# A change to a kernel

A Trainium2 kernel in Tile for eight cores. Each change is traced through the code before it is run; then its result is given, and at the end why.

## The inputs

From the reference program:

~~~python
kernel_name = 'mk_xattn_ffn_d1_seqx_r2_04179d'
~~~

The reference program's inputs, by name, type and shape, before any split over the cores:

~~~text
x: bfloat16 [16, 256, 2048]
ctx_4096: bfloat16 [16, 256, 2048]
L0_xattn_Wq: bfloat16 [512, 256]
L0_xattn_Wk: bfloat16 [512, 256]
L0_xattn_Wv: bfloat16 [512, 256]
L0_xattn_Wo: bfloat16 [256, 512]
L0_xattn_bo: bfloat16 [256]
L0_xattn_g: bfloat16 [1, 256, 1]
L0_ffn_W_res: bfloat16 [16, 2048]
L0_ffn_W_pre: bfloat16 [4, 2048]
L0_ffn_W_post: bfloat16 [4, 2048]
L0_ffn_H_res_base: bfloat16 [4, 4]
L0_ffn_H_pre_base: bfloat16 [4]
L0_ffn_H_post_base: bfloat16 [4]
L0_ffn_gate: bfloat16 [1]
L0_ffn_W_branch: bfloat16 [512, 512]
~~~

## The kernel

This version passes the check below.

~~~python
from concourse import bass, mybir
from concourse.libnrt import PhysicalAddress, get_dma_mask_from_physical, logical_to_physical_core_id
BF = mybir.dt.bfloat16
F32 = mybir.dt.float32
ET = mybir.EngineType
ALU = mybir.AluOpType
AX = mybir.AxisListType
AF = mybir.ActivationFunctionType
NB = 2
N = 2048
C = 256
HID = 512
ITERS = 50
def input_shard_spec():
    d = ("core_a", "core_b", "hbm")
    return {"x": (d, None, None), "ctx_4096": (d, None, None)}
class K:
    def __init__(self, tc, ins, outs, pools):
        self.tc, self.nc, self.ins, self.out = tc, tc.nc, ins, outs[0]
        self.cp, self.wp, self.ps, self.dp = pools
    def const(self, shape, dt, name):
        return self.cp.tile(shape, dt, name=name)
    def w(self, shape, dt, tag, bufs=1):
        return self.wp.tile(shape, dt, name=tag, tag=tag, bufs=bufs)
    def big(self):
        return self.ps.tile([128, 1024], F32, name="big", tag="big", bufs=2)
    def tr(self):
        return self.ps.tile([128, 1024], BF, name="tr", tag="tr", bufs=2)
    def sm(self):
        return self.ps.tile([128, 512], F32, name="sm", tag="sm", bufs=2)
    def loads(self):
        nc, ins = self.nc, self.ins
        I = lambda k: (lambda h: h[tuple([slice(None)] * len(h.shape))])(ins["L0_xattn_" + k])
        F = lambda k: (lambda h: h[tuple([slice(None)] * len(h.shape))])(ins["L0_ffn_" + k])
        self.ident = self.const([128, 128], BF, "ident")
        nc.gpsimd.memset(self.ident[:], 1.0)
        nc.gpsimd.affine_select(out=self.ident[:], in_=self.ident[:], pattern=[[-1, 128]],
                                compare_op=ALU.is_equal, fill=0.0, base=0, channel_multiplier=1)
        self.ind = self.const([128, 2], BF, "ind")
        nc.gpsimd.memset(self.ind[:], 0.0)
        nc.gpsimd.memset(self.ind[0:64, 0:1], 1.0)
        nc.gpsimd.memset(self.ind[64:128, 1:2], 1.0)
        self.ones = self.const([128, 128], BF, "ones")
        nc.gpsimd.memset(self.ones[:], 1.0)
        self.eps5 = self.const([128, 1], F32, "eps5")
        nc.gpsimd.memset(self.eps5[:], 1e-5)
        self.epsr = self.const([128, 1], F32, "epsr")
        nc.gpsimd.memset(self.epsr[:], 1.1920929e-07)
        self.sb20 = self.const([128, 1], F32, "sb20")
        nc.gpsimd.memset(self.sb20[:], 10.0 * 0.6931471805599453)
        self.x = [self.const([128, 2, N], BF, f"x{b}") for b in range(NB)]
        self.cx = [self.w([128, 2, N], BF, "cx", 2) for b in range(NB)]
        self.raw = {}
        def wl(k):
            self.raw[k] = self.w([128, 4, 256], BF, "raw" + k)
            nc.sync.dma_start(out=self.raw[k][:], in_=I(k).rearrange("(a p) c -> p a c", p=128))
        def lx(b):
            for ct in range(2):
                nc.sync.dma_start(out=self.x[b][:, ct, :], in_=ins["x"][b, ct * 128:(ct + 1) * 128, :])
        def lc(b):
            for h in range(4):
                nc.sync.dma_start(out=self.cx[b][:, :, h * 512:(h + 1) * 512],
                                  in_=ins["ctx_4096"][b, :, h * 512:(h + 1) * 512].rearrange("(a p) n -> p a n", p=128))
        wl("Wk")
        lc(0)
        lx(0)
        wl("Wq")
        wl("Wv")
        self.rawWo = self.w([128, 2, 512], BF, "rawWo")
        nc.sync.dma_start(out=self.rawWo[:], in_=I("Wo").rearrange("(a p) c -> p a c", p=128))
        lx(1)
        lc(1)
        self.bo = self.w([128, C], BF, "bo")
        nc.sync.dma_start(out=self.bo[:], in_=I("bo").unsqueeze(0).to_broadcast([128, C]))
        gr = self.w([128, 2], BF, "gr")
        for ct in range(2):
            nc.sync.dma_start(out=gr[:, ct:ct + 1], in_=I("g")[0, ct * 128:(ct + 1) * 128, :])
        self.g16 = self.const([128, 2], F32, "g16")
        nc.vector.tensor_scalar(out=self.g16[:], in0=gr[:], scalar1=16.0, scalar2=None, op0=ALU.mult)
        self.bo8 = self.const([128, C], F32, "bo8")
        nc.vector.tensor_scalar(out=self.bo8[:], in0=self.bo[:], scalar1=0.125, scalar2=None, op0=ALU.mult)
        self.w24 = self.w([24, N], BF, "D", 2)
        nc.sync.dma_start(out=self.w24[0:16, :], in_=F("W_res")[:, :])
        nc.sync.dma_start(out=self.w24[16:20, :], in_=F("W_pre")[:, :])
        nc.sync.dma_start(out=self.w24[20:24, :], in_=F("W_post")[:, :])
        base = self.w([128, 24], BF, "base")
        nc.sync.dma_start(out=base[:, 0:16], in_=F("H_res_base").rearrange("a b -> (a b)").unsqueeze(0).to_broadcast([128, 16]))
        nc.sync.dma_start(out=base[:, 16:20], in_=F("H_pre_base").unsqueeze(0).to_broadcast([128, 4]))
        nc.sync.dma_start(out=base[:, 20:24], in_=F("H_post_base").unsqueeze(0).to_broadcast([128, 4]))
        self.base = self.const([128, 24], F32, "basef")
        nc.vector.tensor_copy(out=self.base[:], in_=base[:])
        gt = self.w([128, 1], BF, "gt")
        nc.sync.dma_start(out=gt[:], in_=F("gate").unsqueeze(0).to_broadcast([128, 1]))
        self.Wb = self.const([128, 4, 512], BF, "Wb")
        nc.sync.dma_start(out=self.Wb[:], in_=F("W_branch").rearrange("(a p) c -> p a c", p=128))
        ga = self.w([128, 4], F32, "ga")
        nc.vector.tensor_scalar(out=ga[:, 3:4], in0=gt[:], scalar1=-1.0, scalar2=None, op0=ALU.mult)
        nc.vector.tensor_tensor(out=ga[:, 0:1], in0=ga[:, 3:4], in1=gt[:], op=ALU.min)
        nc.scalar.activation(out=ga[:, 1:2], in_=ga[:, 0:1], func=AF.Exp)
        nc.vector.tensor_scalar(out=ga[:, 2:3], in0=ga[:, 1:2], scalar1=1.0, scalar2=None, op0=ALU.add)
        rs = self.w([128, 2], F32, "gars")
        nc.vector.reciprocal(out=rs[:, 0:1], in_=ga[:, 2:3])
        nc.vector.tensor_scalar(out=rs[:, 1:2], in0=rs[:, 0:1], scalar1=-1.0, scalar2=1.0, op0=ALU.mult, op1=ALU.add)
        neg = self.w([128, 1], F32, "ganeg")
        nc.vector.tensor_scalar(out=neg[:], in0=gt[:], scalar1=0.0, scalar2=None, op0=ALU.is_lt)
        dlt = self.w([128, 1], F32, "gadl")
        nc.vector.tensor_tensor(out=dlt[:], in0=rs[:, 1:2], in1=rs[:, 0:1], op=ALU.subtract)
        self.gv = self.const([128, 2], F32, "gv")
        nc.vector.scalar_tensor_tensor(out=self.gv[:, 0:1], in0=dlt[:], scalar=neg[:, 0:1], in1=rs[:, 0:1], op0=ALU.mult, op1=ALU.add)
        nc.vector.tensor_scalar(out=self.gv[:, 1:2], in0=self.gv[:, 0:1], scalar1=-1.0, scalar2=1.0, op0=ALU.mult, op1=ALU.add)
        self.eye = self.const([128, 16], F32, "eye")
        nc.gpsimd.memset(self.eye[:], 0.0)
        for i in range(4):
            nc.gpsimd.memset(self.eye[:, 5 * i:5 * i + 1], 1.0)
    def prep(self, k, eng):
        nc = self.nc
        T = self.const([128, 2, 512], BF, k + "T")
        t = self.tr()
        for ct in range(2):
            for a in range(4):
                nc.tensor.transpose(t[:, ct * 512 + a * 128: ct * 512 + a * 128 + 128],
                                    self.raw[k][:, a, ct * 128:(ct + 1) * 128], self.ident[:])
        if eng == "v":
            nc.vector.tensor_copy(out=T[:].rearrange("p a c -> p (a c)"), in_=t[:])
        else:
            nc.scalar.copy(T[:].rearrange("p a c -> p (a c)"), t[:])
        return T
    def prep2(self):
        nc = self.nc
        self.WoT = self.const([128, 4, 256], BF, "WoT")
        t = self.tr()
        for h in range(4):
            for a in range(2):
                nc.tensor.transpose(t[:, h * 256 + a * 128: h * 256 + a * 128 + 128],
                                    self.rawWo[:, a, h * 128:(h + 1) * 128], self.ident[:])
        nc.vector.tensor_copy(out=self.WoT[:].rearrange("p a c -> p (a c)"), in_=t[:])
        self.w24T = self.const([128, 16, 25], BF, "w24T")
        nc.gpsimd.memset(self.w24T[:, :, 24:25], 1.0)
        t = self.tr()
        for nt in range(16):
            nc.tensor.transpose(t[:, nt * 24: nt * 24 + 24], self.w24[:, nt * 128:(nt + 1) * 128], self.ident[0:24, 0:24])
        nc.vector.tensor_copy(out=self.w24T[:, :, 0:24], in_=t[:, 0:384].rearrange("p (a c) -> p a c", a=16))
        s = self.sm()
        for nt in range(16):
            nc.tensor.matmul(s[:, 0:24], lhsT=self.ones[:], rhs=self.w24T[:, nt, 0:24], start=nt == 0, stop=nt == 15)
        self.wsum = self.const([128, 24], F32, "wsum")
        nc.vector.tensor_copy(out=self.wsum[:], in_=s[:, 0:24])
    def stats(self, src, tag):
        nc = self.nc
        st = self.w([128, 4, 6], F32, "st", 2)
        for j in range(4):
            nc.vector.bn_stats(out=st[:, j, :], in_=src[:, j * 512:(j + 1) * 512])
        mv = self.w([128, 2], F32, tag, 2)
        nc.vector.bn_aggr(out=mv[:], in_=st[:])
        return mv
    def ln1(self, b):
        nc = self.nc
        self.xh[b] = self.w([128, 2, N], BF, "xh", 1)
        for ct in range(2):
            mv = self.stats(self.x[b][:, ct, :], f"mv1_{ct}")
            r = self.w([128, 2], F32, f"r1_{ct}", 2)
            nc.scalar.activation(out=r[:, 0:1], in_=mv[:, 1:2], func=AF.Ln, bias=self.eps5[:])
            nc.scalar.activation(out=r[:, 1:2], in_=r[:, 0:1], func=AF.Exp, scale=-0.5)
            nc.vector.tensor_scalar(out=self.xh[b][:, ct, :], in0=self.x[b][:, ct, :], scalar1=mv[:, 0:1], scalar2=r[:, 1:2],
                                    op0=ALU.subtract, op1=ALU.mult)
    def kphase(self, b):
        nc = self.nc
        cx = self.cx[b]
        ek = self.w([128, 16, 512], BF, "ek", 1)
        cT = self.w([128, 16, 257], BF, "cT", 1)
        nc.gpsimd.memset(cT[:, :, 256:257], 1.0)
        for nb in range(4):
            for h in range(2):
                p = self.big()
                for q in range(2):
                    nt = nb * 4 + h * 2 + q
                    for ct in range(2):
                        nc.tensor.matmul(p[:, q * 512:(q + 1) * 512], lhsT=cx[:, ct, nt * 128:(nt + 1) * 128],
                                         rhs=self.WkT[:, ct, :], start=ct == 0, stop=ct == 1)
                nt = nb * 4 + h * 2
                nc.scalar.activation(out=ek[:, nt:nt + 2, :].rearrange("p a c -> p (a c)"), in_=p[:], func=AF.Exp)
            t = self.tr()
            for q in range(4):
                nt = nb * 4 + q
                for ct in range(2):
                    nc.tensor.transpose(t[:, q * 256 + ct * 128: q * 256 + ct * 128 + 128],
                                        cx[:, ct, nt * 128:(nt + 1) * 128], self.ident[:])
            nc.vector.tensor_copy(out=cT[:, nb * 4:nb * 4 + 4, 0:256], in_=t[:].rearrange("p (a c) -> p a c", a=4))
        self.ek[b], self.cT[b] = ek, cT
    def qphase(self, b):
        nc = self.nc
        eq = self.w([128, 4, N], BF, "eq", 2)
        for hf in range(2):
            for ot in range(4):
                p = self.big()
                for q in range(2):
                    nb = hf * 2 + q
                    for ct in range(2):
                        nc.tensor.matmul(p[:, q * 512:(q + 1) * 512], lhsT=self.WqT[:, ct, ot * 128:(ot + 1) * 128],
                                         rhs=self.xh[b][:, ct, nb * 512:(nb + 1) * 512], start=ct == 0, stop=ct == 1)
                nc.scalar.activation(out=eq[:, ot, hf * 1024:(hf + 1) * 1024], in_=p[:], func=AF.Exp)
        self.eq[b] = eq
        s = self.sm()
        for nt in range(16):
            for ot in range(4):
                nc.tensor.matmul(s[:, nt * 8 + ot * 2: nt * 8 + ot * 2 + 2], lhsT=eq[:, ot, nt * 128:(nt + 1) * 128],
                                 rhs=self.ind[:], start=True, stop=True)
        rS = self.w([128, 8, 16], BF, "rS", 2)
        with nc.allow_low_precision(reason="bf16 softmax denominators"):
            nc.vector.reciprocal(out=rS[:].rearrange("p h a -> p a h"), in_=s[:, 0:128].rearrange("p (a h) -> p a h", a=16))
        t = self.tr()
        nc.tensor.transpose(t[:, 0:128], rS[:].rearrange("p h a -> p (h a)"), self.ident[:])
        rT = self.w([128, 128], BF, "rT", 2)
        nc.vector.tensor_copy(out=rT[:], in_=t[:, 0:128])
        d = self.dp.tile([8, N], BF, name=f"rd{b}")
        nc.sync.dma_start(out=d[:].rearrange("h (a n) -> (h a) n", a=16), in_=rT[:])
        rb = self.w([128, 4, N], BF, "rb", 1)
        for hf in range(2):
            src = d[:].rearrange("(o h) n -> h o n", h=2)[hf:hf + 1]
            nc.sync.dma_start(out=rb[hf * 64:hf * 64 + 64], in_=src.to_broadcast([64, 4, N]))
        for nb in range(4):
            sl = slice(nb * 512, nb * 512 + 512)
            nc.vector.tensor_tensor(out=eq[:, :, sl], in0=eq[:, :, sl], in1=rb[:, :, sl], op=ALU.mult)
    def gphase(self, b):
        nc = self.nc
        Gn = self.w([128, 4, 256], BF, "Gn", 1)
        rk = self.w([128, 4], F32, "rk", 2)
        for ot in range(4):
            g = self.sm()
            for nt in range(16):
                nc.tensor.matmul(g[:, 0:257], lhsT=self.ek[b][:, nt, ot * 128:(ot + 1) * 128], rhs=self.cT[b][:, nt, :],
                                 start=nt == 0, stop=nt == 15)
            nc.vector.reciprocal(out=rk[:, ot:ot + 1], in_=g[:, 256:257])
            nc.vector.tensor_scalar(out=Gn[:, ot, :], in0=g[:, 0:256], scalar1=rk[:, ot:ot + 1], scalar2=None, op0=ALU.mult)
        t = self.tr()
        for ot in range(4):
            for ct in range(2):
                nc.tensor.transpose(t[:, ct * 512 + ot * 128: ct * 512 + ot * 128 + 128], Gn[:, ot, ct * 128:(ct + 1) * 128], self.ident[:])
        GT = self.w([128, 2, 512], BF, "GT", 1)
        nc.vector.tensor_copy(out=GT[:].rearrange("p a c -> p (a c)"), in_=t[:])
        s = self.sm()
        for hp in range(4):
            for ct in range(2):
                nc.tensor.matmul(s[:, hp * 128:(hp + 1) * 128], lhsT=self.WvT[:, ct, hp * 128:(hp + 1) * 128],
                                 rhs=GT[:, ct, hp * 128:(hp + 1) * 128], start=ct == 0, stop=ct == 1)
        bd = self.bd
        sv = s[:].rearrange("p (h d) -> p h d", h=4)
        nc.vector.tensor_copy(out=bd[0:64, :, 0:64], in_=sv[0:64, :, 0:64])
        nc.vector.tensor_copy(out=bd[64:128, :, 64:128], in_=sv[64:128, :, 64:128])
        p = self.big()
        for hp in range(4):
            nc.tensor.matmul(p[:, hp * 256:(hp + 1) * 256], lhsT=bd[:, hp, :], rhs=self.WoT[:, hp, :], start=True, stop=True)
        MT = self.w([128, 4, 256], BF, "MT", 2)
        nc.vector.scalar_tensor_tensor(out=MT[:], in0=p[:].rearrange("p (h c) -> p h c", h=4), scalar=0.125,
                                       in1=self.bo8[:].unsqueeze(1).to_broadcast([128, 4, 256]), op0=ALU.mult, op1=ALU.add)
        self.MT[b] = MT
    def xw(self, b):
        nc = self.nc
        xT = self.w([128, 16, 256], BF, "xT", 1)
        for g in range(4):
            t = self.tr()
            for q in range(4):
                nt = g * 4 + q
                for ct in range(2):
                    nc.tensor.transpose(t[:, q * 256 + ct * 128: q * 256 + ct * 128 + 128], self.x[b][:, ct, nt * 128:(nt + 1) * 128], self.ident[:])
            nc.scalar.copy(xT[:, g * 4:g * 4 + 4, :].rearrange("p a c -> p (a c)"), t[:])
        s = self.sm()
        for ct in range(2):
            for nt in range(16):
                nc.tensor.matmul(s[:, ct * 25:ct * 25 + 25], lhsT=xT[:, nt, ct * 128:(ct + 1) * 128], rhs=self.w24T[:, nt, :],
                                 start=nt == 0, stop=nt == 15)
        xw = self.w([128, 2, 25], F32, "xw", 2)
        nc.vector.tensor_copy(out=xw[:].rearrange("p a c -> p (a c)"), in_=s[:, 0:50])
        self.xwv[b] = xw
    def outphase(self, b):
        nc = self.nc
        qh, MT = self.eq[b], self.MT[b]
        oT = self.w([128, 16, 256], BF, "oT", 1)
        ss = self.w([128, 16], F32, "ss", 2)
        sc = self.w([128, 16], F32, "sc", 2)
        sq = self.w([128, 256], BF, "sq", 2)
        for g in range(4):
            p = self.big()
            for q in range(4):
                nt = g * 4 + q
                for ot in range(4):
                    nc.tensor.matmul(p[:, q * 256:(q + 1) * 256], lhsT=qh[:, ot, nt * 128:(nt + 1) * 128], rhs=MT[:, ot, :],
                                     start=ot == 0, stop=ot == 3)
            for q in range(4):
                nc.scalar.activation(out=sq[:], in_=p[:, q * 256:(q + 1) * 256], func=AF.Square, accum_out=ss[:, g * 4 + q:g * 4 + q + 1])
            gs = slice(g * 4, g * 4 + 4)
            nc.vector.tensor_scalar(out=sc[:, gs], in0=ss[:, gs], scalar1=1e-24, scalar2=1048576.0, op0=ALU.max, op1=ALU.mult)
            nc.scalar.activation(out=sc[:, gs], in_=sc[:, gs], func=AF.Ln)
            nc.scalar.activation(out=sc[:, gs], in_=sc[:, gs], func=AF.Exp, scale=-0.5, bias=self.sb20[:])
            nc.vector.tensor_tensor(out=oT[:, gs, :], in0=p[:].rearrange("p (a c) -> p a c", a=4),
                                    in1=sc[:, gs].unsqueeze(2).to_broadcast([128, 4, 256]), op=ALU.mult)
        s = self.sm()
        for ct in range(2):
            for nt in range(16):
                nc.tensor.matmul(s[:, ct * 25:ct * 25 + 25], lhsT=oT[:, nt, ct * 128:(ct + 1) * 128], rhs=self.w24T[:, nt, :],
                                 start=nt == 0, stop=nt == 15)
        x1W = self.w([128, 2, 25], F32, "x1W", 2)
        for ct in range(2):
            nc.vector.scalar_tensor_tensor(out=x1W[:, ct, :], in0=s[:, ct * 25:ct * 25 + 25], scalar=self.g16[:, ct:ct + 1],
                                           in1=self.xwv[b][:, ct, :], op0=ALU.mult, op1=ALU.add)
        self.x1W[b] = x1W
        x1 = self.w([128, 2, N], BF, "x1", 2)
        nm = self.w([128, 2], F32, "nm", 2)
        nc.vector.tensor_scalar(out=nm[:], in0=x1W[:, :, 24], scalar1=-1.0 / N, scalar2=None, op0=ALU.mult)
        va = self.w([128, 2, 2], F32, "va", 2)
        sq2 = self.w([128, 1024], BF, "sq2", 1)
        self.nm[b], self.va[b] = nm, va
        for ct in range(2):
            for hf in range(2):
                t = self.tr()
                for q in range(8):
                    nc.tensor.transpose(t[:, q * 128:(q + 1) * 128], oT[:, hf * 8 + q, ct * 128:(ct + 1) * 128], self.ident[:])
                nc.vector.scalar_tensor_tensor(out=x1[:, ct, hf * 1024:(hf + 1) * 1024], in0=t[:], scalar=self.g16[:, ct:ct + 1],
                                               in1=self.x[b][:, ct, hf * 1024:(hf + 1) * 1024], op0=ALU.mult, op1=ALU.add)
                nc.scalar.activation(out=sq2[:], in_=x1[:, ct, hf * 1024:(hf + 1) * 1024], func=AF.Square, bias=nm[:, ct:ct + 1],
                                     accum_out=va[:, ct, hf:hf + 1])
        self.x1[b] = x1
    def ffn1(self, b):
        nc = self.nc
        nm, va = self.nm[b], self.va[b]
        var_ = self.w([128, 2], F32, "var", 2)
        nc.vector.tensor_reduce(out=var_[:], in_=va[:], axis=AX.X, op=ALU.add)
        nc.vector.tensor_scalar(out=var_[:], in0=var_[:], scalar1=1.0 / N, scalar2=None, op0=ALU.mult)
        var = var_[:]
        lv = self.w([128, 2], F32, "lv", 2)
        r2 = self.w([128, 2], F32, "r2", 2)
        sg = self.w([128, 2], F32, "sg", 2)
        tmp = self.w([128, 2], F32, "tmpa", 2)
        A = self.w([128, 2], F32, "Aa", 2)
        nc.scalar.activation(out=lv[:], in_=var, func=AF.Ln, bias=self.eps5[:])
        nc.scalar.activation(out=r2[:], in_=lv[:], func=AF.Exp, scale=-0.5)
        nc.scalar.activation(out=sg[:], in_=lv[:], func=AF.Exp, scale=0.5)
        nc.vector.tensor_tensor(out=tmp[:], in0=r2[:], in1=r2[:], op=ALU.mult)
        nc.vector.tensor_tensor(out=tmp[:], in0=tmp[:], in1=var, op=ALU.mult)
        nc.scalar.activation(out=tmp[:], in_=tmp[:], func=AF.Ln, bias=self.epsr[:])
        nc.scalar.activation(out=tmp[:], in_=tmp[:], func=AF.Exp, scale=-0.5)
        nc.vector.tensor_tensor(out=A[:], in0=tmp[:], in1=r2[:], op=ALU.mult)
        L = self.w([128, 2, 24], F32, "L", 2)
        for ct in range(2):
            nc.vector.scalar_tensor_tensor(out=L[:, ct, :], in0=self.wsum[:], scalar=nm[:, ct:ct + 1], in1=self.x1W[b][:, ct, 0:24], op0=ALU.mult, op1=ALU.add)
            nc.vector.scalar_tensor_tensor(out=L[:, ct, :], in0=L[:, ct, :], scalar=A[:, ct:ct + 1], in1=self.base[:], op0=ALU.mult, op1=ALU.add)
        self.L[b], self.sg[b] = L, sg
        self.r2v[b] = r2
    def ffn2(self, b):
        nc = self.nc
        x1, nm, r2, L = self.x1[b], self.nm[b], self.r2v[b], self.L[b]
        zb = self.w([128, 2], F32, "zb", 2)
        nc.vector.tensor_tensor(out=zb[:], in0=nm[:], in1=r2[:], op=ALU.mult)
        pm = self.w([128, 2], F32, "pm", 2)
        nc.vector.tensor_scalar(out=pm[:], in0=nm[:], scalar1=-1.0, scalar2=None, op0=ALU.mult)
        self.pm[b] = pm
        z = x1
        for ct in range(2):
            nc.scalar.activation(out=z[:, ct, :], in_=x1[:, ct, :], func=AF.Identity, scale=r2[:, ct:ct + 1], bias=zb[:, ct:ct + 1])
        HL = L[:, :, 16:24].rearrange("p a (k j) -> p a k j", k=2)
        mx = self.w([128, 2, 2], F32, "hmx", 2)
        H = self.w([128, 2, 2, 4], F32, "H", 2)
        nc.vector.tensor_reduce(out=mx[:], in_=HL, axis=AX.X, op=ALU.max)
        nc.vector.tensor_tensor(out=H[:], in0=HL, in1=mx[:].unsqueeze(3).to_broadcast([128, 2, 2, 4]), op=ALU.subtract)
        Hf = H[:].rearrange("p a k j -> p (a k j)")
        nc.scalar.activation(out=Hf, in_=Hf, func=AF.Exp)
        nc.vector.tensor_reduce(out=mx[:], in_=H[:], axis=AX.X, op=ALU.add)
        rc = self.w([128, 2, 2], F32, "hrc", 2)
        nc.vector.reciprocal(out=rc[:], in_=mx[:])
        nc.vector.tensor_tensor(out=H[:], in0=H[:], in1=rc[:].unsqueeze(3).to_broadcast([128, 2, 2, 4]), op=ALU.mult)
        y = self.w([128, 2, 512], BF, "y", 2)
        Dp = self.w([128, 2, 4, 128], BF, "Dp", 2)
        self.Dy[b] = self.w([128, 2, 4, 128], BF, "Dy", 2)
        for ct in range(2):
            for j in range(4):
                nc.scalar.activation(out=Dp[:, ct, j, :], in_=self.ident[:], func=AF.Copy, scale=H[:, ct, 0, j:j + 1])
            p = self.sm()
            for k in range(4):
                for j in range(4):
                    nc.tensor.matmul(p[:, k * 128:(k + 1) * 128], lhsT=z[:, ct, j * 512 + k * 128: j * 512 + k * 128 + 128],
                                     rhs=Dp[:, ct, j, :], start=j == 0, stop=j == 3)
            xp = self.w([128, 512], BF, "xp", 2)
            nc.scalar.copy(xp[:], p[:])
            p = self.sm()
            for k in range(4):
                nc.tensor.matmul(p[:], lhsT=xp[:, k * 128:(k + 1) * 128], rhs=self.Wb[:, k, :], start=k == 0, stop=k == 3)
            nc.scalar.copy(y[:, ct, :], p[:])
            for j in range(4):
                nc.scalar.activation(out=self.Dy[b][:, ct, j, :], in_=self.ident[:], func=AF.Copy, scale=H[:, ct, 1, j:j + 1])
        self.z[b], self.y[b], self.H[b] = z, y, H
    def sink(self, b):
        nc = self.nc
        L = self.L[b]
        P = self.w([128, 2, 4, 4], F32, "P", 2)
        PT = P[:].rearrange("p a i j -> p a j i")
        Z = L[:, :, 0:16].rearrange("p a (i j) -> p a i j", i=4)
        m = self.w([128, 2, 4], F32, "sm_m", 2)
        r = self.w([128, 2, 4], F32, "sm_r", 2)
        bc = lambda t: t[:].unsqueeze(3).to_broadcast([128, 2, 4, 4])
        bcT = lambda t: t[:].unsqueeze(2).to_broadcast([128, 2, 4, 4])
        fl = lambda t: t[:].rearrange("p a i j -> p (a i j)")
        E = self.w([128, 2, 4, 4], F32, "E", 2)
        nc.vector.tensor_reduce(out=m[:], in_=Z, axis=AX.X, op=ALU.max)
        nc.vector.tensor_tensor(out=P[:], in0=Z, in1=bc(m), op=ALU.subtract)
        nc.scalar.activation(out=fl(E), in_=fl(P), func=AF.Exp, scale=10.0)
        nc.vector.tensor_reduce(out=m[:], in_=E[:], axis=AX.X, op=ALU.add)
        mf = m[:].rearrange("p a i -> p (a i)")
        nc.scalar.activation(out=mf, in_=mf, func=AF.Ln)
        nc.vector.tensor_scalar(out=m[:], in0=m[:], scalar1=0.1, scalar2=None, op0=ALU.mult)
        nc.vector.tensor_tensor(out=P[:], in0=P[:], in1=bc(m), op=ALU.subtract)
        nc.vector.tensor_reduce(out=m[:], in_=PT, axis=AX.X, op=ALU.max)
        nc.vector.tensor_tensor(out=P[:], in0=P[:], in1=bcT(m), op=ALU.subtract)
        nc.scalar.activation(out=fl(P), in_=fl(P), func=AF.Exp, scale=10.0)
        for it in range(ITERS):
            if it > 0:
                nc.vector.tensor_reduce(out=m[:], in_=P[:], axis=AX.X, op=ALU.add)
                nc.vector.reciprocal(out=r[:], in_=m[:])
                nc.vector.tensor_tensor(out=P[:], in0=P[:], in1=bc(r), op=ALU.mult)
            nc.vector.tensor_reduce(out=m[:], in_=PT, axis=AX.X, op=ALU.add)
            nc.vector.reciprocal(out=r[:], in_=m[:])
            nc.vector.tensor_tensor(out=P[:], in0=P[:], in1=bcT(r), op=ALU.mult)
        cf = self.w([128, 2], F32, "cf", 2)
        nc.vector.tensor_scalar(out=cf[:], in0=self.sg[b][:], scalar1=self.gv[:, 1:2], scalar2=None, op0=ALU.add)
        Cm = self.w([128, 2, 16], F32, "Cm", 2)
        eyc = self.w([128, 2, 16], F32, "eyc", 2)
        for ct in range(2):
            nc.vector.tensor_scalar(out=eyc[:, ct, :], in0=self.eye[:], scalar1=cf[:, ct:ct + 1], scalar2=None, op0=ALU.mult)
        nc.vector.scalar_tensor_tensor(out=Cm[:], in0=P[:].rearrange("p a i j -> p a (i j)"), scalar=self.gv[:, 0:1], in1=eyc[:], op0=ALU.mult, op1=ALU.add)
        self.Cm[b] = Cm
    def mix(self, b):
        nc = self.nc
        Cm, z, y = self.Cm[b], self.z[b], self.y[b]
        for ct in range(2):
            D = self.w([128, N], BF, "D", 2)[:].rearrange("p (a c) -> p a c", a=16)
            o = self.mine[b * 2 + ct]
            for hf in range(2):
                for ij in range(hf * 8, hf * 8 + 8):
                    if b == 0 or ij % 3 == 2:
                        nc.scalar.activation(out=D[:, ij, :], in_=self.ident[:], func=AF.Copy, scale=Cm[:, ct, ij:ij + 1])
                    else:
                        nc.vector.tensor_scalar(out=D[:, ij, :], in0=self.ident[:], scalar1=Cm[:, ct, ij:ij + 1], scalar2=None, op0=ALU.mult)
                p = self.big()
                for q in range(2):
                    i = hf * 2 + q
                    nc.tensor.matmul(p[:, q * 512:(q + 1) * 512], lhsT=self.Dy[b][:, ct, i, :], rhs=y[:, ct, :], start=True, stop=False)
                    for j in range(4):
                        nc.tensor.matmul(p[:, q * 512:(q + 1) * 512], lhsT=D[:, i * 4 + j, :], rhs=z[:, ct, j * 512:(j + 1) * 512],
                                         start=False, stop=j == 3)
                if b == 0 or hf == 0:
                    nc.scalar.activation(out=o[:, hf * 1024:(hf + 1) * 1024], in_=p[:], func=AF.Identity, bias=self.pm[b][:, ct:ct + 1])
                else:
                    nc.vector.tensor_scalar(out=o[:, hf * 1024:(hf + 1) * 1024], in0=p[:], scalar1=self.pm[b][:, ct:ct + 1], scalar2=None, op0=ALU.add)
    def ship(self, cc):
        tc, nc = self.tc, self.nc
        of = self.out.rearrange("b (k p) n -> (b k) p n", p=128)
        for arm in tc.SwitchCoreId([ET.Pool, ET.SP], n=128):
            rank = arm.logical % 8
            root = logical_to_physical_core_id(arm.logical - rank, 0, trn_type="TRN2")
            pa = PhysicalAddress.from_phys(root)
            if rank == 0:
                cc.wait_entry_barrier(synchronizes=[l[:] for l in self.land])
            for t in range(4):
                if rank == 0:
                    n = 0
                    for r in range(1, 8):
                        s = logical_to_physical_core_id(arm.logical + r, 0, trn_type="TRN2")
                        n += bin(get_dma_mask_from_physical(s, root)).count("1")
                    cc.wait_inc(cc.sems[t], n, acquire=[self.land[t][:]])
                    nc.sync.dma_start(out=of[t], in_=self.mine[t])
                    for r in range(1, 8):
                        nc.sync.dma_start(out=of[4 * r + t], in_=self.land[t][r - 1])
                else:
                    mask = get_dma_mask_from_physical(arm.pa.phys, root)
                    cc.remote_dma(self.land[t][rank - 1], self.mine[t], remote_sem=cc.sems[t],
                                  pid=pa.pnc, routing_id=pa.rid, dma_engine_mask=mask)
    def build(self):
        nc, tc = self.nc, self.tc
        for a in "xh ek cT eq MT xwv x1W x1 L sg nm va pm r2v z y H Dy Cm".split():
            setattr(self, a, {})
        self.land = [self.dp.tile([7, 128, N], BF, name=f"land{t}") for t in range(4)]
        nc.scalar.preload_act_table_set("natural_log_exp_and_others")
        self.loads()
        self.bd = self.const([128, 4, 128], BF, "bd")
        nc.gpsimd.memset(self.bd[:], 0.0)
        self.WkT = self.prep("Wk", "a")
        self.kphase(0)
        self.WqT = self.prep("Wq", "v")
        self.ln1(0)
        self.qphase(0)
        self.WvT = self.prep("Wv", "v")
        self.prep2()
        self.gphase(0)
        self.ln1(1)
        self.qphase(1)
        self.xw(0)
        self.outphase(0)
        self.kphase(1)
        self.xw(1)
        self.gphase(1)
        self.outphase(1)
        self.ffn1(1)
        self.sink(1)
        self.ffn1(0)
        self.sink(0)
        self.ffn2(0)
        self.ffn2(1)
        m2 = [self.w([128, 2, N], BF, "cx", 2) for b in range(NB)]
        self.mine = [m2[t // 2][:, t % 2, :] for t in range(4)]
        with tc.collective(replica_groups=[list(range(8))], shared_outs=[l[:] for l in self.land], sems=4) as cc:
            self.mix(0)
            self.mix(1)
            self.ship(cc)
def kernel(tc, ins, outs):
    with tc.sbuf_pool(name="cp", bufs=1) as cp, tc.sbuf_pool(name="wp", bufs=1) as wp, \
            tc.psum_pool(name="ps", bufs=1) as ps, \
            tc.tile_pool(name="dp", bufs=1, space=bass.MemoryType.DRAM) as dp:
        K(tc, ins, outs, (cp, wp, ps, dp)).build()
~~~

## The check

Each version is built for the chip and then run in the instruction-level simulator with its race detector on. The run must end, and the outputs must be finite and agree with the reference within bounds. A version can fail by a data race, a semaphore race, a deadlock, NaN or inf, wrong values, a read of memory that it has not written, or a refusal by the build. The simulator fills memory that was never written with NaN and refuses most reads of bytes that still belong to an earlier tile. Tile gives a tile its slot at its first write; tiles of one tag take their slots in the order in which the code first writes them, while other ready work may be reordered; a deadlock over slots is found when the kernel is built.

## Change 1, to the kernel above

~~~diff
--- before.py
+++ after.py
@@ -22,6 +22,10 @@
         return self.cp.tile(shape, dt, name=name)
     def w(self, shape, dt, tag, bufs=1):
         return self.wp.tile(shape, dt, name=tag, tag=tag, bufs=bufs)
+    def sml(self, shape, tag, b, dt=F32):
+        return self.cp.tile(shape, dt, name=f"{tag}_{b}")
+    def trf(self):
+        return self.ps.tile([128, 512], F32, name="tr", tag="tr", bufs=2)
     def big(self):
         return self.ps.tile([128, 1024], F32, name="big", tag="big", bufs=2)
     def tr(self):
@@ -187,19 +191,22 @@
                                         cx[:, ct, nt * 128:(nt + 1) * 128], self.ident[:])
             nc.vector.tensor_copy(out=cT[:, nb * 4:nb * 4 + 4, 0:256], in_=t[:].rearrange("p (a c) -> p a c", a=4))
         self.ek[b], self.cT[b] = ek, cT
-    def qphase(self, b):
-        nc = self.nc
-        eq = self.w([128, 4, N], BF, "eq", 2)
-        for hf in range(2):
-            for ot in range(4):
-                p = self.big()
-                for q in range(2):
-                    nb = hf * 2 + q
-                    for ct in range(2):
-                        nc.tensor.matmul(p[:, q * 512:(q + 1) * 512], lhsT=self.WqT[:, ct, ot * 128:(ot + 1) * 128],
-                                         rhs=self.xh[b][:, ct, nb * 512:(nb + 1) * 512], start=ct == 0, stop=ct == 1)
-                nc.scalar.activation(out=eq[:, ot, hf * 1024:(hf + 1) * 1024], in_=p[:], func=AF.Exp)
-        self.eq[b] = eq
+    def qpart(self, b, hf, ots):
+        nc = self.nc
+        if b not in self.eq:
+            self.eq[b] = self.w([128, 4, N], BF, "eq", 2)
+        eq = self.eq[b]
+        for ot in ots:
+            p = self.big()
+            for q in range(2):
+                nb = hf * 2 + q
+                for ct in range(2):
+                    nc.tensor.matmul(p[:, q * 512:(q + 1) * 512], lhsT=self.WqT[:, ct, ot * 128:(ot + 1) * 128],
+                                     rhs=self.xh[b][:, ct, nb * 512:(nb + 1) * 512], start=ct == 0, stop=ct == 1)
+            nc.scalar.activation(out=eq[:, ot, hf * 1024:(hf + 1) * 1024], in_=p[:], func=AF.Exp)
+    def qnorm(self, b):
+        nc = self.nc
+        eq = self.eq[b]
         s = self.sm()
         for nt in range(16):
             for ot in range(4):
@@ -221,38 +228,41 @@
         for nb in range(4):
             sl = slice(nb * 512, nb * 512 + 512)
             nc.vector.tensor_tensor(out=eq[:, :, sl], in0=eq[:, :, sl], in1=rb[:, :, sl], op=ALU.mult)
-    def gphase(self, b):
+    def gphase(self, b, fill=None):
         nc = self.nc
         Gn = self.w([128, 4, 256], BF, "Gn", 1)
-        rk = self.w([128, 4], F32, "rk", 2)
-        for ot in range(4):
+        GT = self.w([128, 2, 512], BF, "GT", 1)
+        MT = self.w([128, 4, 256], BF, "MT", 2)
+        rk = self.sml([128, 4], "rk", b)
+        bd = self.bd
+        def acc(ot):
             g = self.sm()
             for nt in range(16):
                 nc.tensor.matmul(g[:, 0:257], lhsT=self.ek[b][:, nt, ot * 128:(ot + 1) * 128], rhs=self.cT[b][:, nt, :],
                                  start=nt == 0, stop=nt == 15)
             nc.vector.reciprocal(out=rk[:, ot:ot + 1], in_=g[:, 256:257])
             nc.vector.tensor_scalar(out=Gn[:, ot, :], in0=g[:, 0:256], scalar1=rk[:, ot:ot + 1], scalar2=None, op0=ALU.mult)
-        t = self.tr()
-        for ot in range(4):
+        def chain(ot):
+            t = self.tr()
             for ct in range(2):
-                nc.tensor.transpose(t[:, ct * 512 + ot * 128: ct * 512 + ot * 128 + 128], Gn[:, ot, ct * 128:(ct + 1) * 128], self.ident[:])
-        GT = self.w([128, 2, 512], BF, "GT", 1)
-        nc.vector.tensor_copy(out=GT[:].rearrange("p a c -> p (a c)"), in_=t[:])
-        s = self.sm()
-        for hp in range(4):
+                nc.tensor.transpose(t[:, ct * 128:ct * 128 + 128], Gn[:, ot, ct * 128:(ct + 1) * 128], self.ident[:])
+            hd = slice(ot * 128, ot * 128 + 128)
+            nc.vector.tensor_copy(out=GT[:, :, hd], in_=t[:, 0:256].rearrange("p (a c) -> p a c", a=2))
+            c = self.trf()
             for ct in range(2):
-                nc.tensor.matmul(s[:, hp * 128:(hp + 1) * 128], lhsT=self.WvT[:, ct, hp * 128:(hp + 1) * 128],
-                                 rhs=GT[:, ct, hp * 128:(hp + 1) * 128], start=ct == 0, stop=ct == 1)
-        bd = self.bd
-        sv = s[:].rearrange("p (h d) -> p h d", h=4)
-        nc.vector.tensor_copy(out=bd[0:64, :, 0:64], in_=sv[0:64, :, 0:64])
-        nc.vector.tensor_copy(out=bd[64:128, :, 64:128], in_=sv[64:128, :, 64:128])
-        p = self.big()
-        for hp in range(4):
-            nc.tensor.matmul(p[:, hp * 256:(hp + 1) * 256], lhsT=bd[:, hp, :], rhs=self.WoT[:, hp, :], start=True, stop=True)
-        MT = self.w([128, 4, 256], BF, "MT", 2)
-        nc.vector.scalar_tensor_tensor(out=MT[:], in0=p[:].rearrange("p (h c) -> p h c", h=4), scalar=0.125,
-                                       in1=self.bo8[:].unsqueeze(1).to_broadcast([128, 4, 256]), op0=ALU.mult, op1=ALU.add)
+                nc.tensor.matmul(c[:, 0:128], lhsT=self.WvT[:, ct, hd], rhs=GT[:, ct, hd], start=ct == 0, stop=ct == 1)
+            nc.vector.tensor_copy(out=bd[0:64, ot, 0:64], in_=c[0:64, 0:64])
+            nc.scalar.copy(bd[64:128, ot, 64:128], c[64:128, 64:128])
+            m = self.trf()
+            nc.tensor.matmul(m[:, 0:256], lhsT=bd[:, ot, :], rhs=self.WoT[:, ot, :], start=True, stop=True)
+            nc.vector.scalar_tensor_tensor(out=MT[:, ot, :], in0=m[:, 0:256], scalar=0.125, in1=self.bo8[:], op0=ALU.mult, op1=ALU.add)
+        acc(0)
+        for ot in range(1, 4):
+            acc(ot)
+            chain(ot - 1)
+        if fill:
+            fill()
+        chain(3)
         self.MT[b] = MT
     def xw(self, b):
         nc = self.nc
@@ -276,9 +286,12 @@
         nc = self.nc
         qh, MT = self.eq[b], self.MT[b]
         oT = self.w([128, 16, 256], BF, "oT", 1)
-        ss = self.w([128, 16], F32, "ss", 2)
-        sc = self.w([128, 16], F32, "sc", 2)
+        ss = self.sml([128, 16], "ss", b)
+        s1 = self.sml([128, 16], "s1", b)
+        s2 = self.sml([128, 16], "s2", b)
+        sc = self.sml([128, 16], "sc", b)
         sq = self.w([128, 256], BF, "sq", 2)
+        ws = self.w([128, 16, 25], BF, "ws", 1)
         for g in range(4):
             p = self.big()
             for q in range(4):
@@ -286,52 +299,70 @@
                 for ot in range(4):
                     nc.tensor.matmul(p[:, q * 256:(q + 1) * 256], lhsT=qh[:, ot, nt * 128:(nt + 1) * 128], rhs=MT[:, ot, :],
                                      start=ot == 0, stop=ot == 3)
+            gs = slice(g * 4, g * 4 + 4)
+            of = oT[:, gs, :].rearrange("p a c -> p (a c)")
+            if g % 2:
+                nc.scalar.copy(of, p[:])
+            else:
+                nc.vector.tensor_copy(out=of, in_=p[:])
             for q in range(4):
-                nc.scalar.activation(out=sq[:], in_=p[:, q * 256:(q + 1) * 256], func=AF.Square, accum_out=ss[:, g * 4 + q:g * 4 + q + 1])
-            gs = slice(g * 4, g * 4 + 4)
-            nc.vector.tensor_scalar(out=sc[:, gs], in0=ss[:, gs], scalar1=1e-24, scalar2=1048576.0, op0=ALU.max, op1=ALU.mult)
-            nc.scalar.activation(out=sc[:, gs], in_=sc[:, gs], func=AF.Ln)
-            nc.scalar.activation(out=sc[:, gs], in_=sc[:, gs], func=AF.Exp, scale=-0.5, bias=self.sb20[:])
-            nc.vector.tensor_tensor(out=oT[:, gs, :], in0=p[:].rearrange("p (a c) -> p a c", a=4),
-                                    in1=sc[:, gs].unsqueeze(2).to_broadcast([128, 4, 256]), op=ALU.mult)
+                nt = g * 4 + q
+                nc.scalar.activation(out=sq[:], in_=oT[:, nt, :], func=AF.Square, accum_out=ss[:, nt:nt + 1])
+            if g % 2:
+                hs = slice(g * 4 - 4, g * 4 + 4)
+                nc.vector.tensor_scalar(out=s1[:, hs], in0=ss[:, hs], scalar1=1e-24, scalar2=1048576.0, op0=ALU.max, op1=ALU.mult)
+                nc.scalar.activation(out=s2[:, hs], in_=s1[:, hs], func=AF.Ln)
+                nc.scalar.activation(out=sc[:, hs], in_=s2[:, hs], func=AF.Exp, scale=-0.5, bias=self.sb20[:])
+                nc.vector.tensor_tensor(out=ws[:, hs, :], in0=self.w24T[:, hs, :], in1=sc[:, hs].unsqueeze(2).to_broadcast([128, 8, 25]), op=ALU.mult)
+        self.oT[b], self.sc[b], self.ws[b] = oT, sc, ws
+    def x1phase(self, b):
+        nc = self.nc
+        oT, sc, ws = self.oT[b], self.sc[b], self.ws[b]
+        ds = self.w([128, 16, 128], BF, "ds", 1)
+        for nt in range(16):
+            if b == 1 and nt % 3 == 2:
+                nc.scalar.activation(out=ds[:, nt, :], in_=self.ident[:], func=AF.Copy, scale=sc[:, nt:nt + 1])
+            else:
+                nc.vector.tensor_scalar(out=ds[:, nt, :], in0=self.ident[:], scalar1=sc[:, nt:nt + 1], scalar2=None, op0=ALU.mult)
         s = self.sm()
         for ct in range(2):
             for nt in range(16):
-                nc.tensor.matmul(s[:, ct * 25:ct * 25 + 25], lhsT=oT[:, nt, ct * 128:(ct + 1) * 128], rhs=self.w24T[:, nt, :],
+                nc.tensor.matmul(s[:, ct * 25:ct * 25 + 25], lhsT=oT[:, nt, ct * 128:(ct + 1) * 128], rhs=ws[:, nt, :],
                                  start=nt == 0, stop=nt == 15)
-        x1W = self.w([128, 2, 25], F32, "x1W", 2)
+        x1W = self.sml([128, 2, 25], "x1W", b)
         for ct in range(2):
             nc.vector.scalar_tensor_tensor(out=x1W[:, ct, :], in0=s[:, ct * 25:ct * 25 + 25], scalar=self.g16[:, ct:ct + 1],
                                            in1=self.xwv[b][:, ct, :], op0=ALU.mult, op1=ALU.add)
         self.x1W[b] = x1W
         x1 = self.w([128, 2, N], BF, "x1", 2)
-        nm = self.w([128, 2], F32, "nm", 2)
+        nm = self.sml([128, 2], "nm", b)
         nc.vector.tensor_scalar(out=nm[:], in0=x1W[:, :, 24], scalar1=-1.0 / N, scalar2=None, op0=ALU.mult)
-        va = self.w([128, 2, 2], F32, "va", 2)
-        sq2 = self.w([128, 1024], BF, "sq2", 1)
+        va = self.sml([128, 2, 4], "va", b)
+        sq2 = self.w([128, 512], BF, "sq2", 2)
         self.nm[b], self.va[b] = nm, va
-        for ct in range(2):
-            for hf in range(2):
-                t = self.tr()
-                for q in range(8):
-                    nc.tensor.transpose(t[:, q * 128:(q + 1) * 128], oT[:, hf * 8 + q, ct * 128:(ct + 1) * 128], self.ident[:])
-                nc.vector.scalar_tensor_tensor(out=x1[:, ct, hf * 1024:(hf + 1) * 1024], in0=t[:], scalar=self.g16[:, ct:ct + 1],
-                                               in1=self.x[b][:, ct, hf * 1024:(hf + 1) * 1024], op0=ALU.mult, op1=ALU.add)
-                nc.scalar.activation(out=sq2[:], in_=x1[:, ct, hf * 1024:(hf + 1) * 1024], func=AF.Square, bias=nm[:, ct:ct + 1],
-                                     accum_out=va[:, ct, hf:hf + 1])
+        for hf in range(4):
+            for ct in range(2):
+                t = self.trf()
+                for q in range(4):
+                    nt = hf * 4 + q
+                    nc.tensor.matmul(t[:, q * 128:(q + 1) * 128], lhsT=oT[:, nt, ct * 128:(ct + 1) * 128], rhs=ds[:, nt, :], start=True, stop=True)
+                sl = slice(hf * 512, hf * 512 + 512)
+                nc.vector.scalar_tensor_tensor(out=x1[:, ct, sl], in0=t[:], scalar=self.g16[:, ct:ct + 1],
+                                               in1=self.x[b][:, ct, sl], op0=ALU.mult, op1=ALU.add)
+                nc.scalar.activation(out=sq2[:], in_=x1[:, ct, sl], func=AF.Square, bias=nm[:, ct:ct + 1], accum_out=va[:, ct, hf:hf + 1])
         self.x1[b] = x1
     def ffn1(self, b):
         nc = self.nc
         nm, va = self.nm[b], self.va[b]
-        var_ = self.w([128, 2], F32, "var", 2)
+        var_ = self.sml([128, 2], "var", b)
         nc.vector.tensor_reduce(out=var_[:], in_=va[:], axis=AX.X, op=ALU.add)
         nc.vector.tensor_scalar(out=var_[:], in0=var_[:], scalar1=1.0 / N, scalar2=None, op0=ALU.mult)
         var = var_[:]
-        lv = self.w([128, 2], F32, "lv", 2)
-        r2 = self.w([128, 2], F32, "r2", 2)
-        sg = self.w([128, 2], F32, "sg", 2)
-        tmp = self.w([128, 2], F32, "tmpa", 2)
-        A = self.w([128, 2], F32, "Aa", 2)
+        lv = self.sml([128, 2], "lv", b)
+        r2 = self.sml([128, 2], "r2", b)
+        sg = self.sml([128, 2], "sg", b)
+        tmp = self.sml([128, 2], "tmpa", b)
+        A = self.sml([128, 2], "Aa", b)
         nc.scalar.activation(out=lv[:], in_=var, func=AF.Ln, bias=self.eps5[:])
         nc.scalar.activation(out=r2[:], in_=lv[:], func=AF.Exp, scale=-0.5)
         nc.scalar.activation(out=sg[:], in_=lv[:], func=AF.Exp, scale=0.5)
@@ -340,7 +371,7 @@
         nc.scalar.activation(out=tmp[:], in_=tmp[:], func=AF.Ln, bias=self.epsr[:])
         nc.scalar.activation(out=tmp[:], in_=tmp[:], func=AF.Exp, scale=-0.5)
         nc.vector.tensor_tensor(out=A[:], in0=tmp[:], in1=r2[:], op=ALU.mult)
-        L = self.w([128, 2, 24], F32, "L", 2)
+        L = self.sml([128, 2, 24], "L", b)
         for ct in range(2):
             nc.vector.scalar_tensor_tensor(out=L[:, ct, :], in0=self.wsum[:], scalar=nm[:, ct:ct + 1], in1=self.x1W[b][:, ct, 0:24], op0=ALU.mult, op1=ALU.add)
             nc.vector.scalar_tensor_tensor(out=L[:, ct, :], in0=L[:, ct, :], scalar=A[:, ct:ct + 1], in1=self.base[:], op0=ALU.mult, op1=ALU.add)
@@ -349,23 +380,23 @@
     def ffn2(self, b):
         nc = self.nc
         x1, nm, r2, L = self.x1[b], self.nm[b], self.r2v[b], self.L[b]
-        zb = self.w([128, 2], F32, "zb", 2)
+        zb = self.sml([128, 2], "zb", b)
         nc.vector.tensor_tensor(out=zb[:], in0=nm[:], in1=r2[:], op=ALU.mult)
-        pm = self.w([128, 2], F32, "pm", 2)
+        pm = self.sml([128, 2], "pm", b)
         nc.vector.tensor_scalar(out=pm[:], in0=nm[:], scalar1=-1.0, scalar2=None, op0=ALU.mult)
         self.pm[b] = pm
         z = x1
         for ct in range(2):
             nc.scalar.activation(out=z[:, ct, :], in_=x1[:, ct, :], func=AF.Identity, scale=r2[:, ct:ct + 1], bias=zb[:, ct:ct + 1])
         HL = L[:, :, 16:24].rearrange("p a (k j) -> p a k j", k=2)
-        mx = self.w([128, 2, 2], F32, "hmx", 2)
-        H = self.w([128, 2, 2, 4], F32, "H", 2)
+        mx = self.sml([128, 2, 2], "hmx", b)
+        H = self.sml([128, 2, 2, 4], "H", b)
         nc.vector.tensor_reduce(out=mx[:], in_=HL, axis=AX.X, op=ALU.max)
         nc.vector.tensor_tensor(out=H[:], in0=HL, in1=mx[:].unsqueeze(3).to_broadcast([128, 2, 2, 4]), op=ALU.subtract)
         Hf = H[:].rearrange("p a k j -> p (a k j)")
         nc.scalar.activation(out=Hf, in_=Hf, func=AF.Exp)
         nc.vector.tensor_reduce(out=mx[:], in_=H[:], axis=AX.X, op=ALU.add)
-        rc = self.w([128, 2, 2], F32, "hrc", 2)
+        rc = self.sml([128, 2, 2], "hrc", b)
         nc.vector.reciprocal(out=rc[:], in_=mx[:])
         nc.vector.tensor_tensor(out=H[:], in0=H[:], in1=rc[:].unsqueeze(3).to_broadcast([128, 2, 2, 4]), op=ALU.mult)
         y = self.w([128, 2, 512], BF, "y", 2)
@@ -374,14 +405,14 @@
         for ct in range(2):
             for j in range(4):
                 nc.scalar.activation(out=Dp[:, ct, j, :], in_=self.ident[:], func=AF.Copy, scale=H[:, ct, 0, j:j + 1])
-            p = self.sm()
+            p = self.trf()
             for k in range(4):
                 for j in range(4):
                     nc.tensor.matmul(p[:, k * 128:(k + 1) * 128], lhsT=z[:, ct, j * 512 + k * 128: j * 512 + k * 128 + 128],
                                      rhs=Dp[:, ct, j, :], start=j == 0, stop=j == 3)
             xp = self.w([128, 512], BF, "xp", 2)
             nc.scalar.copy(xp[:], p[:])
-            p = self.sm()
+            p = self.trf()
             for k in range(4):
                 nc.tensor.matmul(p[:], lhsT=xp[:, k * 128:(k + 1) * 128], rhs=self.Wb[:, k, :], start=k == 0, stop=k == 3)
             nc.scalar.copy(y[:, ct, :], p[:])
@@ -391,15 +422,15 @@
     def sink(self, b):
         nc = self.nc
         L = self.L[b]
-        P = self.w([128, 2, 4, 4], F32, "P", 2)
+        P = self.sml([128, 2, 4, 4], "P", b)
         PT = P[:].rearrange("p a i j -> p a j i")
         Z = L[:, :, 0:16].rearrange("p a (i j) -> p a i j", i=4)
-        m = self.w([128, 2, 4], F32, "sm_m", 2)
-        r = self.w([128, 2, 4], F32, "sm_r", 2)
+        m = self.sml([128, 2, 4], "sm_m", b)
+        r = self.sml([128, 2, 4], "sm_r", b)
         bc = lambda t: t[:].unsqueeze(3).to_broadcast([128, 2, 4, 4])
         bcT = lambda t: t[:].unsqueeze(2).to_broadcast([128, 2, 4, 4])
         fl = lambda t: t[:].rearrange("p a i j -> p (a i j)")
-        E = self.w([128, 2, 4, 4], F32, "E", 2)
+        E = self.sml([128, 2, 4, 4], "E", b)
         nc.vector.tensor_reduce(out=m[:], in_=Z, axis=AX.X, op=ALU.max)
         nc.vector.tensor_tensor(out=P[:], in0=Z, in1=bc(m), op=ALU.subtract)
         nc.scalar.activation(out=fl(E), in_=fl(P), func=AF.Exp, scale=10.0)
@@ -419,10 +450,10 @@
             nc.vector.tensor_reduce(out=m[:], in_=PT, axis=AX.X, op=ALU.add)
             nc.vector.reciprocal(out=r[:], in_=m[:])
             nc.vector.tensor_tensor(out=P[:], in0=P[:], in1=bcT(r), op=ALU.mult)
-        cf = self.w([128, 2], F32, "cf", 2)
+        cf = self.sml([128, 2], "cf", b)
         nc.vector.tensor_scalar(out=cf[:], in0=self.sg[b][:], scalar1=self.gv[:, 1:2], scalar2=None, op0=ALU.add)
-        Cm = self.w([128, 2, 16], F32, "Cm", 2)
-        eyc = self.w([128, 2, 16], F32, "eyc", 2)
+        Cm = self.sml([128, 2, 16], "Cm", b)
+        eyc = self.sml([128, 2, 16], "eyc", b)
         for ct in range(2):
             nc.vector.tensor_scalar(out=eyc[:, ct, :], in0=self.eye[:], scalar1=cf[:, ct:ct + 1], scalar2=None, op0=ALU.mult)
         nc.vector.scalar_tensor_tensor(out=Cm[:], in0=P[:].rearrange("p a i j -> p a (i j)"), scalar=self.gv[:, 0:1], in1=eyc[:], op0=ALU.mult, op1=ALU.add)
@@ -475,7 +506,7 @@
                                   pid=pa.pnc, routing_id=pa.rid, dma_engine_mask=mask)
     def build(self):
         nc, tc = self.nc, self.tc
-        for a in "xh ek cT eq MT xwv x1W x1 L sg nm va pm r2v z y H Dy Cm".split():
+        for a in "xh ek cT eq MT xwv x1W x1 L sg nm va pm oT sc ws r2v z y H Dy Cm".split():
             setattr(self, a, {})
         self.land = [self.dp.tile([7, 128, N], BF, name=f"land{t}") for t in range(4)]
         nc.scalar.preload_act_table_set("natural_log_exp_and_others")
@@ -486,22 +517,29 @@
         self.kphase(0)
         self.WqT = self.prep("Wq", "v")
         self.ln1(0)
-        self.qphase(0)
-        self.WvT = self.prep("Wv", "v")
+        for hf in range(2):
+            self.qpart(0, hf, range(4))
+        self.WvT = self.prep("Wv", "a")
+        self.qnorm(0)
         self.prep2()
-        self.gphase(0)
         self.ln1(1)
-        self.qphase(1)
+        self.gphase(0, lambda: self.qpart(1, 0, [0, 1, 2]))
+        self.qpart(1, 0, [3])
+        self.qpart(1, 1, range(4))
+        self.qnorm(1)
+        self.outphase(0)
         self.xw(0)
-        self.outphase(0)
         self.kphase(1)
+        self.x1phase(0)
         self.xw(1)
         self.gphase(1)
         self.outphase(1)
+        self.x1phase(1)
         self.ffn1(1)
         self.sink(1)
-        self.ffn1(0)
-        self.sink(0)
+        with tc.high_priority(offset=300):
+            self.ffn1(0)
+            self.sink(0)
         self.ffn2(0)
         self.ffn2(1)
         m2 = [self.w([128, 2, N], BF, "cx", 2) for b in range(NB)]
~~~

### Trace

1. The diff in order.
   - Helpers: `sml` takes single tiles from `cp` named `tag_b`; `trf` gives an fp32 [128, 512] tile under PSUM tag `tr`.
   - `qphase` splits into `qpart` (tag `big`, `eq`) and `qnorm` (`sm`, `tr`, `rb`).
   - `gphase` becomes `acc`/`chain` per `ot`, with `tr` and `trf` tiles, slices of `GT`, `bd`, `MT`, and a `fill` call.
   - `outphase` stores raw `oT`, adds `s1`, `s2`, `ws`. `x1phase` adds `ds` [128, 16, 128], fp32 `trf` results, `va` of four sums, `sq2` [128, 512] times 2.
   - `ffn1`, `ffn2`, `sink`: small tiles move to `cp`; two `sm()` become `trf()`.
   - `build`: new dictionaries, new phase order, `tc.high_priority(offset=300)`.

2. PSUM first: does tag `tr` grow? `tr()` is 1024 × 2 = 2048 bytes; `trf()` is 512 × 4 = 2048 bytes. Both are one bank. `big` is 4096 bytes × 2 = 4 banks, `tr` 2, `sm` 2: eight banks, as before. No matmul output exceeds 512 columns.

3. Does `chain` lock the two `tr` slots? For ot=0, t takes a slot, and the copy into `GT[:, :, hd]` is its last reader. c takes the other; its last readers are the two copies into `bd`. m can use t's slot, whose reader precedes the `WvT` matmuls. For ot=1 and ot=3 the same chain repeats with all earlier tiles having ended. No tile waits on a later one, so no cycle. The scalar and vector copies out of c touch partitions 64–127 and 0–63 respectively, and Tile orders same-bank pairs in any case.

4. Does an accumulation group lose its bits? In `x1phase` each q writes its own 128 columns with `start=True, stop=True`; nothing accumulates later, so clearing bits does no harm. In `s`, ct=0 runs nt 0..15 to its end before ct=1 starts. c accumulates ct 0, 1 alone in its bank. m is one matmul.

5. `qpart(1, 0, [0,1,2])` inside gphase(0): who writes its reads? `xh[1]` comes from `ln1(1)`, now before `gphase(0)`. Tag `xh` has one slot, and all readers of `xh[0]`, `qpart(0, 0..1)`, come earlier. `eq[1]` takes the second slot. hf=0 gets ots 0–2, then 3; hf=1 gets 0–3. All eight blocks are written before `qnorm(1)` reads them. `rb` has one slot; batch 0's multiplies are earlier in the code.

6. `oT`, `ws`, `ds` have one slot each. Order: outphase(0), x1phase(0), outphase(1), x1phase(1). Batch 0's readers precede batch 1's first writes. `xw(0)` still precedes `x1phase(0)`, which reads `self.xwv[0]`. `kphase(1)` overwrites `ek`, `cT` after gphase(0). `WvT` and `WoT` are made before gphase(0).

7. Values: `oT` is now unscaled, and `ws[n, c] = w24T * sc`, so `oT.T @ ws` is the old projection. Column 24 of `w24T` is 1.0, so it sums the normalised rows. `ds` is diag(sc), and `oT[:, nt, ct].T @ ds` yields channels by tokens times sc, the old transpose scaled. hf 0..3 with q 0..3 covers nt 0..15, slices of 512 up to 2048. `va` has four entries and the reduce over X sums them. The arithmetic holds within bf16 rounding.

8. Names in `cp`: `const` gives one tile per name without a tag, and `sml` does the same. `x1W_0`, `r2_0`, `sc_0` and the rest collide with none of `x0`, `x1`, `ident`; each is taken once per b. The high-priority block uses only such tiles, so priority cannot reorder a shared slot. Whether `high_priority` takes `offset` is builder code not printed.

9. Space: is there room for 4096 bytes of `ds` and more? Per partition, sizes rounded up to 32 bytes. `cp` consts of the old code: ident 256, ind 32, ones 256, three biases 96, x 16384, g16 32, bo8 1024, basef 96, Wb 4096, gv 32, eye 64, WkT/WqT/WvT 6144, WoT 2048, w24T 800, wsum 96, bd 1024. Sum 32480.

10. `wp`, large tags: cx 16384, raw weights 6144, rawWo 2048, bo 512, D 8192, xh 8192, ek 16384, cT 8224, eq 32768, rS and rT 1024, rb 16384, Gn 2048, GT 2048, MT 4096, xT 8192, xw 448, oT 8192, sq 1024, x1 16384, sq2 2048, y 4096, Dp 4096, Dy 4096, xp 2048: 175072. Load-time and statistics smalls (gr, base, gt, ga, gars, ganeg, gadl, st, mv1, r1) add 704: 175776.

11. The smalls later moved by `sml` were two slots each: rk 32, ss and sc 128, x1W 224, nm, va, var 96, lv to Aa 160, L 192, zb and pm 64, hmx, H, hrc 128, P and E 256, sm_m and sm_r 64, cf 32, Cm and eyc 256. That is 1632 × 2 = 3264. Moving them changes nothing, two tiles either way; `va` of 32 bytes still fits its pad. Old total: 32480 + 175776 + 3264 = 211520.

12. The Trainium skill's SBUF page gives 224 KiB active less 16 KiB of descriptor scratch, about 208 KiB, or 212992 bytes. The old code fits with 1472 to spare. New bytes: `s1`, `s2` 64 × 2 × 2 = 256; `ws` 16 × 25 × 2 = 800; `ds` 4096; `sq2` 1024 × 2 against 2048 × 1, no change. Growth 5152, new total 216672: 3680 over.

13. Can anything offset that? No `wp` tag of size was dropped; `rawWk`, `cx` and the rest keep their own slots, since slots belong to tags and both pools stay open for the whole kernel. Removing the 32-byte padding saves far less than 3680. The remaining doubt is the "about" in the limit: the printed code does not set it.

14. Weighing: dataflow, banks, slots and arithmetic close. The addition of `ds` and `ws` to a nearly full SBUF does not. It would be met at the build, before any run. The forecast is a refusal for lack of space, with the exact limit as the open point.

Verdict before the run: the build refuses it (chance of passing: 24 in 100).

### Result

The version was refused by the build.

~~~text
ValueError: Not enough space for pool "wp" with 176.4375 kb per partition, max_allocated=0 in MemoryType.SB. There was 172.6875 kb per partition left
Pool allocated at kernel.py:598
~~~

## Trying a fix

Step 12 found it. Step 10's 175776 bytes plus `ws` 800 and `ds` 4096 are exactly the message's 176.4375 kb for `wp`; 172.6875 kb was left, so 3840 bytes lack. Tag `D` holds two 4096-byte slots, idle between `prep2` and `mix`; `ds` fits there.

~~~diff
--- before.py
+++ after.py
@@ -319,5 +319,5 @@
         nc = self.nc
         oT, sc, ws = self.oT[b], self.sc[b], self.ws[b]
-        ds = self.w([128, 16, 128], BF, "ds", 1)
+        ds = self.w([128, 16, 128], BF, "D", 2)
         for nt in range(16):
             if b == 1 and nt % 3 == 2:
~~~

Dropping tag `ds` leaves `wp` at 176576 bytes, 256 under the 176832 left. Tag `D` is first written as `w24`, two `ds`, then four `D`; the readers of each tile stand before the next use of its slot, so no cycle is seen. The new risk is that thin margin. The size was known, so the body was traced; a numerical or scheduling fault behind the refusal stays possible, but the traced arithmetic closes. Chance of passing: 88 in 100.

The patched version passed the check.

The run confirms that sharing tag `D` brings `wp` within the space left, and that nothing behind the refusal fails the check; the patched version was not run on a chip. The patch cures the fault and keeps the whole change. It gives up separate space for `ds`: the first `D` tiles in `mix` wait for the last readers of the tiles that held their slots. The raw-weight tags, dead after `prep` and `prep2`, are another place to save.

## Why change 1 failed

Every tag of these two pools keeps its slots for the whole kernel, since both pools stay open for the whole kernel, and the build adds them up per partition before anything runs. The message bears this out, since its figure for `wp` is the sum over all its tags; the SBUF page of the Trainium skill gives about 208 KiB usable. Before the change nothing but a small reserve protected these lines: the growth is 5152 bytes, so the old kernel fitted with 1312 to spare.

On a chip. The build refuses this version, so no program exists and nothing reaches a chip.

The trace in hindsight. Steps 9 to 13 decided it, and their `wp` sum is exact. Step 12's "1472 to spare" and "3680 over" are false because "212992 bytes" is not the space the build offered: 176832 left plus the 36000 counted for `cp` is 212832, giving 1312 and 3840. The 160-byte difference is not explained by the printed lines. Step 12 took the limit from the skill's "about 208 KiB", a doubt step 13 named and the result settles. Step 8 left `high_priority` to unseen code; the patched version keeps that line and passes.

To carry over. When a change adds tags of their own to nearly full SBUF pools, add up every tag in bytes against the limit; moving small two-slot tiles into another pool under one name per batch frees nothing.
